# A change to a kernel

A Trainium2 kernel in raw Bass for eight cores. Each change is traced through the code before it is run; then its result is given, and at the end why.

## The inputs

From the reference program:

~~~python
kernel_name = 'mk_macaron_d1_jaxref_1024_4806f2'
def setup_inputs(seed: int = 0):
    np.random.seed(seed)
    _w = jnp.asarray
    def _L0_attn_setup():
        import jax, jax.numpy as jnp
        import numpy as np
        DIM = 1024
        NUM_HEADS = 16
        HEAD_DIM = DIM // NUM_HEADS
        EPS = 1e-06
        def _xavier(key, shape, gain=0.1):
            fan_in, fan_out = (shape[1], shape[0])
            limit = gain * np.sqrt(6.0 / (fan_in + fan_out))
            return jax.random.uniform(key, shape, jnp.float32, -limit, limit)
        def _phi(x):
            return jax.nn.elu(x) + 1.0
        key = jax.random.key(seed)
        kx, kq, kk, kv, ko = jax.random.split(key, 5)
        B, N = (4, 4096)
        return {'x': jax.random.normal(kx, (B, N, DIM), jnp.float32), 'Wq': _xavier(kq, (DIM, DIM)), 'bq': jnp.zeros((DIM,), jnp.float32), 'Wk': _xavier(kk, (DIM, DIM)), 'bk': jnp.zeros((DIM,), jnp.float32), 'Wv': _xavier(kv, (DIM, DIM)), 'bv': jnp.zeros((DIM,), jnp.float32), 'Wo': _xavier(ko, (DIM, DIM)), 'bo': jnp.zeros((DIM,), jnp.float32)}
    _L0_attn_in = _L0_attn_setup()
    def _L0_ffn_setup():
        import jax, jax.numpy as jnp
        import numpy as np
        key = jax.random.key(seed)
        kx, kw = jax.random.split(key)
        x = jax.random.normal(kx, (32, 4096, 1024), dtype=jnp.float32)
        weight = jax.random.normal(kw, (1024, 1024), dtype=jnp.float32) * 0.01
        return {'x': x, 'weight': weight}
    _L0_ffn_in = _L0_ffn_setup()
    _d = {
        "L0_attn_x": _L0_attn_in["x"],
        "L0_attn_Wq": _L0_attn_in["Wq"],
        "L0_attn_bq": _L0_attn_in["bq"],
        "L0_attn_Wk": _L0_attn_in["Wk"],
        "L0_attn_bk": _L0_attn_in["bk"],
        "L0_attn_Wv": _L0_attn_in["Wv"],
        "L0_attn_bv": _L0_attn_in["bv"],
        "L0_attn_Wo": _L0_attn_in["Wo"],
        "L0_attn_bo": _L0_attn_in["bo"],
        "L0_ffn_weight": _L0_ffn_in["weight"],
    }
    _x0 = _d["L0_attn_x"]
    _d["L0_attn_x"] = jax.random.normal(jax.random.fold_in(jax.random.key(seed), 1), (32, 2048, 1024), dtype=_x0.dtype)
    del _x0
    return _d
~~~

## The kernel

This version passes the check below. Lines that stand in the diff are not repeated here, as marked.

~~~python
import numpy as np
from contextlib import ExitStack
import concourse.bass as bass
import concourse.mybir as mybir
from concourse.bass_utils import run_bass_kernel_spmd
F32 = mybir.dt.float32
BF16 = mybir.dt.bfloat16
AF = mybir.ActivationFunctionType
ALU = mybir.AluOpType
NCORE = 8
SEQ_PER_CORE = 4
SEQ_LEN = 2048
D = 1024
P = 128
NJ = SEQ_LEN // P
NT = SEQ_PER_CORE * NJ
# ... lines 17 to 32 stand in the diff
    nc = bass.Bass("TRN2", target_bir_lowering=False)
    x = nc.dram_tensor("x", [SEQ_PER_CORE, SEQ_LEN, D], F32, kind="ExternalInput").ap()
    wqT = nc.dram_tensor("wqT", [D, D], F32, kind="ExternalInput").ap()
    wkT = nc.dram_tensor("wkT", [D, D], F32, kind="ExternalInput").ap()
    wvT = nc.dram_tensor("wvT", [D, D], F32, kind="ExternalInput").ap()
    woT = nc.dram_tensor("woT", [D, D], F32, kind="ExternalInput").ap()
    wfT = nc.dram_tensor("wfT", [D, D], F32, kind="ExternalInput").ap()
    bqc = nc.dram_tensor("bqc", [P, 8], F32, kind="ExternalInput").ap()
    bk = nc.dram_tensor("bk", [1, D], F32, kind="ExternalInput").ap()
    bvh = nc.dram_tensor("bvh", [2, D // 2], F32, kind="ExternalInput").ap()
# ... lines 43 to 49 stand in the diff
    with es:
        sb = lambda name, shape, dt: es.enter_context(nc.sbuf_tensor(name, shape, dt))
        sem = lambda name: es.enter_context(nc.semaphore(name))
# ... lines 53 to 81 stand in the diff
        bqs = sb("bqs", [P, 8], F32)
        bq1 = sb("bq1", [P, 8], F32)
        epsc = sb("epsc", [P, 1], F32)
        epsa = sb("epsa", [P, 1], F32)
        neg1 = sb("neg1", [P, 1], F32)
        st = sb("st", [P, 3, 2, 6], F32)
        mv1 = sb("mv1", [P, 2, 2], F32)
        mv2 = sb("mv2", [P, 2, 2], F32)
        mv3 = sb("mv3", [P, 2, 2], F32)
        ln1 = sb("ln1", [P, 2, 1], F32)
        ln2 = sb("ln2", [P, 2, 1], F32)
        ln3 = sb("ln3", [P, 2, 1], F32)
# ... lines 94 to 177 stand in the diff
            e.memset(epsa[:, :], ATT_EPS).then_inc(gMem, 1)
            e.memset(neg1[:, :], -1.0).then_inc(gMem, 1)
            e.memset(vb[:, :, HD:66], 1.0).then_inc(gMem, 1)
            e.wait_ge(sSw, 5)
# ... lines 182 to 191 stand in the diff
                                in_=bvh[1:2, :].broadcast_to([64, D // 2])).then_inc(gBias, 16)
                    e.dma_start(out=bob[:, :], in_=bo[0:1, :].broadcast_to([P, D])).then_inc(gBias, 16)
# ... lines 194 to 223 stand in the diff
            ins.then_inc(vC, 1)
            v.wait_ge(vC, vn[0])
        def bn_two(v, s, src):
            v.bn_stats(st[:, s, 0, :], src[:, 0:512])
            vsync(v, v.bn_stats(st[:, s, 1, :], src[:, 512:1024]))
        def aggr(v, s, mv):
# ... lines 230 to 278 stand in the diff
                for h in range(2):
                    if 0 <= i < NT:
                        if i == 0 and h == 0:
                            v.wait_ge(gBk, 16)
                            v.tensor_scalar(bk1[:, :], bk1[:, :], 1.0, None, ALU.add).then_inc(vBk, 1)
                            v.wait_ge(vBk, 1)
                        v.wait_ge(tK, 2 * i + h + 1)
                        v.tensor_tensor(kb[:, h * 512:(h + 1) * 512], pB[:, h, :],
# ... lines 287 to 348 stand in the diff
            e.activation(tmp, var, AF.Ln, bias=epsc[:, :]).then_inc(sC, 1)
            e.wait_ge(sC, sn[0])
            e.activation(dst, tmp, AF.Exp, scale=-0.5).then_inc(done, 1)
        def rden(e, den, dst, k):
            e.activation(dst, den, AF.Ln, bias=epsa[:, :]).then_inc(sLd, 1)
            e.wait_ge(sLd, k)
            e.activation(dst, dst, AF.Exp, scale=-1.0).then_inc(sRd, 1)
        @block.scalar
        def _(e):
            def rstd1(a):
                e.wait_ge(vMv1, a + 1)
                if a >= 2:
# ... lines 361 to 382 stand in the diff
                        e.wait_ge(vU1, f - 1)
                    rstd(e, mv2[:, f % 2, 1:2], ln2[:, f % 2, :], rs2[:, f % 2, :], sR2)
                if 0 <= i < NT:
                    e.wait_ge(vKb, 2 * i + 2)
# ... lines 387 to 417 stand in the diff
            return mm
        @block.tensor
# ... lines 420 to 449 stand in the diff
                        e.wait_ge(vQ, 2 * q)
                    if f == 0:
# ... lines 452 to 466 stand in the diff
                    if z % NJ == 0 and z > 0:
                        e.wait_ge(vKvz, z // NJ)
                    for hd in range(16):
                        r, c = HD * (hd % 2), hd // 2
                        mm = e.matmul(pKv[r:r + HD, c // 4, c % 4, :], ek[:, hd * HD:(hd + 1) * HD], vb[:, hd, :],
                                      start=(z % NJ == 0 and c % 4 == 0), stop=(z % NJ == NJ - 1 and c % 4 == 3),
                                      tile_position=(0, r), skip_group_check=True)
                    mm.then_inc(tKV, 1)
# ... lines 475 to 481 stand in the diff
                        e.wait_ge(vY2, t)
                    nb = upto(n + 1) if hasF else upto(n)
# ... lines 484 to 490 stand in the diff
                    if q == 0:
                        e.wait_ge(gWq, 128)
# ... lines 493 to 508 stand in the diff
                        e.wait_ge(gWv, 16)
                    if o >= 1:
                        e.wait_ge(vY3, o)
                    if i >= 1:
                        e.wait_ge(sV, 2 * i)
# ... lines 514 to 520 stand in the diff
                    e.wait_ge(vAt, 8 * (t // 4 + 1))
                    e.wait_ge(vKb, 2 * upto(i + 1))
# ... lines 523 to 531 stand in the diff
                    e.wait_ge(sV, 2 * upto(i + 1))
# ... lines 533 to 539 stand in the diff
def kernel(L0_attn_x, L0_attn_Wq, L0_attn_bq, L0_attn_Wk, L0_attn_bk,
           L0_attn_Wv, L0_attn_bv, L0_attn_Wo, L0_attn_bo, L0_ffn_weight):
    xs = np.ascontiguousarray(np.asarray(L0_attn_x, dtype=np.float32))
    wqT = np.ascontiguousarray(np.asarray(L0_attn_Wq, dtype=np.float32).T)
    wkT = np.ascontiguousarray(np.asarray(L0_attn_Wk, dtype=np.float32).T)
    wvT = np.ascontiguousarray(np.asarray(L0_attn_Wv, dtype=np.float32).T)
    woT = np.ascontiguousarray(np.asarray(L0_attn_Wo, dtype=np.float32).T)
    wfT = np.ascontiguousarray(np.asarray(L0_ffn_weight, dtype=np.float32).T)
    biases = {
        "bqc": np.ascontiguousarray(np.asarray(L0_attn_bq, dtype=np.float32).reshape(8, P).T),
        "bk": np.ascontiguousarray(np.asarray(L0_attn_bk, dtype=np.float32).reshape(1, D)),
        "bvh": np.ascontiguousarray(
            np.asarray(L0_attn_bv, dtype=np.float32).reshape(8, 2, HD).transpose(1, 0, 2).reshape(2, D // 2)),
        "bo": np.ascontiguousarray(np.asarray(L0_attn_bo, dtype=np.float32).reshape(1, D)),
    }
    nc = build_nc()
    in_maps = []
    for k in range(NCORE):
        m = {"x": np.ascontiguousarray(xs[k*SEQ_PER_CORE:(k+1)*SEQ_PER_CORE]),
             "wqT": wqT, "wkT": wkT, "wvT": wvT, "woT": woT, "wfT": wfT}
        m.update(biases)
        in_maps.append(m)
    res = run_bass_kernel_spmd(nc, in_maps, core_ids=list(range(NCORE)))
    return np.concatenate([np.asarray(res.results[k]["out"]) for k in range(NCORE)], axis=0)
~~~

## The check

Each version is built for the chip and then run in the instruction-level simulator with its race detector on. The run must end, and the outputs must be finite and agree with the reference within bounds. A version can fail by a data race, a semaphore race, a deadlock, NaN or inf, wrong values, a read of memory that it has not written, or a refusal by the build. The simulator fills memory that was never written with NaN and refuses most reads of bytes that still belong to an earlier tile. The race detector takes semaphore waits and drains, with what follows from them, as order. Queue order serves between TensorE's matmuls and transposes, except in the row-tile case below; on another engine it does not order a compute instruction's write after an earlier compute instruction's read, whatever the distance. It also counts as data races, when nothing orders them, two engines on one PSUM bank and 32-partition quadrant, reads included; two matmuls from different row tiles of one tiling mode into one bank and quadrant; and two Pool instructions in which different Q7 cores both read or both write the same 16 partitions, the cores being counted from each operand's start partition. A wait on an engine's compute instruction covers its earlier compute instructions. Most reads of SBUF or PSUM bytes last written under another tensor's name are refused, padding included.

## Change 1, to the kernel above

~~~diff
--- before.py
+++ after.py
@@ -17,16 +17,23 @@
 HD = 64
 LN_EPS = 1e-5
 ATT_EPS = 1e-6
-NX = 5
-NY = 4
-NU = 4
-LF = 3
-LX = LF + 2
-LQ = NJ
-LN = LQ + 1
-LA = LN + 3
+NX = 4
+NY = 3
+NXY = NX + NY
+NA = 6
+LF = 2
+LX = LF + 1
+LQ = 2
+LN = NJ + 1
+LA = LN + 4
 LO = LA + 2
+YALL = NT - 19
+NEND = NT + LQ - LN
 HEADS = ((0, 2), (3, 1))
+def ybuf(t):
+    return NX + t % NY if t < YALL else (t - YALL) % NXY
+def yuse(t):
+    return sum(ybuf(j) == ybuf(t) for j in range(t + 1))
 def upto(n):
     return min(max(n, 0), NT)
 def build_nc():
@@ -43,7 +50,6 @@
     bo = nc.dram_tensor("bo", [1, D], F32, kind="ExternalInput").ap()
     out = nc.dram_tensor("out", [SEQ_PER_CORE, SEQ_LEN, D], F32, kind="ExternalOutput").ap()
     y1scr = nc.dram_tensor("y1scr", [NT, P, D], F32, kind="Internal").ap()
-    u1scr = nc.dram_tensor("u1scr", [NT, P, D], BF16, kind="Internal").ap()
     def tok(ap3, t):
         return ap3[t // NJ, (t % NJ) * P:(t % NJ + 1) * P, :]
     es = ExitStack()
@@ -53,29 +59,24 @@
         sw = sb("sw", [P, 8, D], BF16)
         wk = sb("wk", [P, 8, D], BF16)
         wv = sb("wv", [P, 8, D], BF16)
-        wqo = sb("wqo", [P, 2, 8, D], BF16)
-        wq = wqo[:, 0, :, :]
-        wo = wqo[:, 1, :, :]
-        stg = wqo[:, :, :, :].rearrange("p w a b -> p (w a b)").bitcast(F32).rearrange("p (s n) -> p s n", n=D)
-        xt = sb("xt", [P, NX, D], F32)
-        u0 = sb("u0", [P, 2, D], BF16)
-        u0fm = sb("u0fm", [P, 2, 8, P], BF16)
-        u1 = sb("u1", [P, 2, D], BF16)
-        u1fm = sb("u1fm", [P, NU, 8, P], BF16)
+        wq = sb("wq", [P, 8, D], BF16)
+        wo = sb("wo", [P, 8, D], BF16)
+        xy = sb("xy", [P, NXY, D], F32)
+        u0 = sb("u0", [P, D], BF16)
+        u0fm = sb("u0fm", [P, 8, P], BF16)
+        u1 = sb("u1", [P, D], BF16)
+        u1fm = sb("u1fm", [P, 2, 4, 8, P], BF16)
         kb = sb("kb", [P, D], BF16)
         ek = sb("ek", [P, D], BF16)
         vb = sb("vb", [P, 2 * 8, 66], BF16)
-        u1q = sb("u1q", [P, 2, 4, 8, P], BF16)
-        eq = sb("eq", [P, 2, 512], BF16)
-        phiQ = sb("phiQ", [P, 4, 512], BF16)
+        att = sb("att", [P, NA, 8, 512], BF16)
+        stg = att[:, 0:4, :, :].rearrange("p g a b -> p (g a b)").bitcast(F32).rearrange("p (s n) -> p s n", n=D)
         rd = sb("rd", [P, 2, 512], F32)
-        attnfm = sb("attnfm", [P, 2, 8, 512], BF16)
-        yt = sb("yt", [P, NY, D], F32)
+        bz = rd[:, 0, :].rearrange("p (c e) -> p c e", e=HD)
         u2 = sb("u2", [P, D], BF16)
         u2fm = sb("u2fm", [P, 2, 8, P], BF16)
         kvz = sb("kvz", [P, 8, HD], BF16)
         zrep = sb("zrep", [P, 8, HD], BF16)
-        bz = sb("bz", [P, 8, HD], F32)
         bk1 = sb("bk1", [P, D], F32)
         bvb = sb("bvb", [P, 8, HD], F32)
         bob = sb("bob", [P, D], F32)
@@ -94,84 +95,75 @@
         rs1 = sb("rs1", [P, 2, 1], F32)
         rs2 = sb("rs2", [P, 2, 1], F32)
         rs3 = sb("rs3", [P, 2, 1], F32)
+        nm3 = sb("nm3", [P, 2, 1], F32)
         pA = es.enter_context(nc.psum_tensor("pA", [P, 2, 512], F32))
         pB = es.enter_context(nc.psum_tensor("pB", [P, 2, 512], F32))
         pC = es.enter_context(nc.psum_tensor("pC", [P, 2, 512], F32))
         pKV = es.enter_context(nc.psum_tensor("pKV", [P, 2, 512], F32))
         pKv = pKV[:, :, 0:264].rearrange("p b (c e) -> p b c e", e=66)
         flat = lambda ps: ps[:, :, :].rearrange("p b n -> p (b n)")
-        gMem, gBk, gBias = sem("gMem"), sem("gBk"), sem("gBias")
+        gMem, gBk, gBq, gBias = sem("gMem"), sem("gBk"), sem("gBq"), sem("gBias")
         gWq, gWk, gWv, gWo = sem("gWq"), sem("gWk"), sem("gWv"), sem("gWo")
         gStg = [sem(f"gStg{b}") for b in range(8)]
         sSw = sem("sSw")
         dX = [sem(f"dX{b}") for b in range(NX)]
-        dU0T = [sem(f"dU0T{b}") for b in range(2)]
-        dU1T = [sem(f"dU1T{b}") for b in range(NU)]
+        dU0T = sem("dU0T")
+        dU1T = [sem(f"dU1T{b}") for b in range(8)]
         dU2T = [sem(f"dU2T{b}") for b in range(2)]
         dY1o = [sem(f"dY1o{b}") for b in range(NX)]
-        dU1o = [sem(f"dU1o{b}") for b in range(NU)]
-        dY1i = [sem(f"dY1i{b}") for b in range(NY)]
-        dQi = [sem(f"dQi{b}") for b in range(8)]
-        dOut = [sem(f"dOut{b}") for b in range(NY)]
+        dY1i = [sem(f"dY1i{b}") for b in range(NXY)]
+        dOut = [sem(f"dOut{b}") for b in range(NXY)]
         vC, vBk, vMv1, vU0, vY1, vMv2, vU1 = [sem(n) for n in ("vC", "vBk", "vMv1", "vU0", "vY1", "vMv2", "vU1")]
         vBz, vKvz, vKb, vPhiK, vQ, vAt = [sem(n) for n in ("vBz", "vKvz", "vKb", "vPhiK", "vQ", "vAt")]
-        vYb, vY2, vMv3, vU2, vY3 = [sem(n) for n in ("vYb", "vY2", "vMv3", "vU2", "vY3")]
-        sC, sR1, sR2, sR3, sEK, sV, sEQ, sLd, sRd = [
-            sem(n) for n in ("sC", "sR1", "sR2", "sR3", "sEK", "sV", "sEQ", "sLd", "sRd")]
+        vYb, vY2, vMv3, vNm, vY3 = [sem(n) for n in ("vYb", "vY2", "vMv3", "vNm", "vY3")]
+        sC, sR1, sR2, sR3, sEK, sV, sEQ, sLd, sRd, sU2 = [
+            sem(n) for n in ("sC", "sR1", "sR2", "sR3", "sEK", "sV", "sEQ", "sLd", "sRd", "sU2")]
         tF, tKV, tK, tV, tN, tQ, tA, tF2 = [sem(n) for n in ("tF", "tKV", "tK", "tV", "tN", "tQ", "tA", "tF2")]
         block = es.enter_context(nc.Block())
         SLOTS = range(-LX, NT + LO)
         @block.sync
         def _(e):
             def load_x(a):
-                e.dma_start(out=xt[:, a % NX, :], in_=tok(x, a)).then_inc(dX[a % NX], 16)
+                e.dma_start(out=xy[:, a % NX, :], in_=tok(x, a)).then_inc(dX[a % NX], 16)
             def load_wf(c):
                 e.dma_start(out=stg[:, c, :], in_=wfT[c * P:(c + 1) * P, :]).then_inc(gStg[c], 16)
             load_x(0)
-            load_wf(0)
-            load_wf(1)
-            load_x(1)
-            for c in range(2, 6):
+            for c in range(8):
                 load_wf(c)
-            load_x(2)
-            load_wf(6)
-            load_wf(7)
-            load_x(3)
-            load_x(4)
+                if c in (1, 4, 6):
+                    load_x((1, 4, 6).index(c) + 1)
             for i in SLOTS:
                 f = i + LF
                 if 0 <= f < NT:
                     e.wait_ge(vU1, f + 1)
-                    if f >= NU:
-                        e.wait_ge(tV, 2 * (f - NU) + 2)
-                        e.wait_ge(dU1o[f % NU], 16 * (f // NU))
-                    e.dma_start(out=u1fm[:, f % NU, :, :], in_=u1[:, f % 2, :],
-                                transpose=True).then_inc(dU1T[f % NU], 16)
+                    if f >= 8:
+                        e.wait_ge(tQ, 8 * (f // 4 - 1))
+                    e.dma_start(out=u1fm[:, (f // 4) % 2, f % 4, :, :], in_=u1[:, :],
+                                transpose=True).then_inc(dU1T[f % 8], 16)
                 a = i + LX
                 if 0 <= a < NT:
                     e.wait_ge(vU0, a + 1)
-                    if a >= 2:
-                        e.wait_ge(tF, a - 1)
-                    e.dma_start(out=u0fm[:, a % 2, :, :], in_=u0[:, a % 2, :],
-                                transpose=True).then_inc(dU0T[a % 2], 16)
-                if NX <= a + 1 < NT:
-                    e.wait_ge(vU1, a + 2 - NX)
-                    e.wait_ge(dY1o[(a + 1) % NX], 16 * ((a + 1) // NX))
-                    load_x(a + 1)
+                    if a >= 1:
+                        e.wait_ge(tF, a)
+                    e.dma_start(out=u0fm[:, :, :], in_=u0[:, :], transpose=True).then_inc(dU0T, 16)
+                if NX <= a + 2 < NT:
+                    e.wait_ge(vU1, a + 3 - NX)
+                    e.wait_ge(dY1o[(a + 2) % NX], 16 * ((a + 2) // NX))
+                    load_x(a + 2)
                 o = i - LO
                 if 0 <= o < NT:
                     e.wait_ge(vY3, o + 1)
-                    e.dma_start(out=tok(out, o), in_=yt[:, o % NY, :]).then_inc(dOut[o % NY], 16)
+                    e.dma_start(out=tok(out, o), in_=xy[:, ybuf(o), :]).then_inc(dOut[ybuf(o)], 16)
                 t = i - LA
                 if 0 <= t < NT:
-                    e.wait_ge(vU2, t + 1)
+                    e.wait_ge(sU2, t + 1)
                     if t >= 2:
                         e.wait_ge(tF2, t - 1)
                     e.dma_start(out=u2fm[:, t % 2, :, :], in_=u2[:, :],
                                 transpose=True).then_inc(dU2T[t % 2], 16)
             e.wait_ge(vY3, NT)
-            for b in range(NY):
-                e.wait_ge(dOut[b], 16 * len(range(b, NT, NY)))
+            for b in range(NXY):
+                e.wait_ge(dOut[b], 16 * sum(ybuf(t) == b for t in range(NT)))
         @block.gpsimd
         def _(e):
             e.memset(epsc[:, :], LN_EPS).then_inc(gMem, 1)
@@ -182,10 +174,9 @@
             e.dma_start(out=wk[:, :, :], in_=wkT.rearrange("(c p) d -> p c d", p=P)).then_inc(gWk, 16)
             e.dma_start(out=bk1[:, :], in_=bk[0:1, :].broadcast_to([P, D])).then_inc(gBk, 16)
             e.dma_start(out=wv[:, :, :], in_=wvT.rearrange("(c p) d -> p c d", p=P)).then_inc(gWv, 16)
-            e.wait_ge(sSw, 8)
+            e.dma_start(out=bqs[:, :], in_=bqc[:, :]).then_inc(gBq, 16)
             for i in SLOTS:
-                if i == 2:
-                    e.dma_start(out=bqs[:, :], in_=bqc[:, :]).then_inc(gBias, 16)
+                if i == 6:
                     e.dma_start(out=bvb[0:64, :, :].rearrange("p c e -> p (c e)"),
                                 in_=bvh[0:1, :].broadcast_to([64, D // 2])).then_inc(gBias, 16)
                     e.dma_start(out=bvb[64:128, :, :].rearrange("p c e -> p (c e)"),
@@ -194,30 +185,25 @@
                 f = i + LF
                 if 0 <= f < NT:
                     e.wait_ge(vY1, f + 1)
-                    e.dma_start(out=y1scr[f], in_=xt[:, f % NX, :]).then_inc(dY1o[f % NX], 16)
-                    e.wait_ge(dU1T[f % NU], 16 * (f // NU + 1))
-                    e.dma_start(out=u1scr[f], in_=u1fm[:, f % NU, :, :].rearrange("p c n -> p (c n)")).then_inc(
-                        dU1o[f % NU], 16)
-                if 3 <= i < 11:
-                    c = i - 3
-                    e.dma_start(out=wq[:, c, :], in_=wqT[c * P:(c + 1) * P, :]).then_inc(gWq, 16)
+                    e.dma_start(out=y1scr[f], in_=xy[:, f % NX, :]).then_inc(dY1o[f % NX], 16)
+                if -1 <= i < 1:
+                    for c in range(4 * (i + 1), 4 * (i + 2)):
+                        e.dma_start(out=wq[:, c, :], in_=wqT[c * P:(c + 1) * P, :]).then_inc(gWq, 16)
+                if 8 <= i < 16:
+                    c = i - 8
                     for half, head in enumerate(HEADS[c % 2]):
                         head = 4 * (c // 2) + head
                         e.dma_start(out=wo[half * HD:(half + 1) * HD, c, :],
                                     in_=woT[head * HD:(head + 1) * HD, :]).then_inc(gWo, 16)
-                r = i - LQ + 4
-                if 0 <= r < NT:
-                    if r >= 8:
-                        e.wait_ge(tQ, 8 * (r // 4 - 1))
-                    e.wait_ge(dU1o[r % NU], 16 * (r // NU + 1))
-                    e.dma_start(out=u1q[:, (r // 4) % 2, r % 4, :, :].rearrange("p c n -> p (c n)"),
-                                in_=u1scr[r]).then_inc(dQi[r % 8], 16)
                 t = i - LA + 1
                 if 0 <= t < NT:
-                    if t >= NY:
-                        e.wait_ge(dOut[t % NY], 16 * (t // NY))
+                    b = ybuf(t)
+                    if b < NX:
+                        e.wait_ge(dY1o[b], 16 * (NT // NX))
+                    if yuse(t) >= 2:
+                        e.wait_ge(dOut[b], 16 * (yuse(t) - 1))
                     e.wait_ge(dY1o[t % NX], 16 * (t // NX + 1))
-                    e.dma_start(out=yt[:, t % NY, :], in_=y1scr[t]).then_inc(dY1i[t % NY], 16)
+                    e.dma_start(out=xy[:, b, :], in_=y1scr[t]).then_inc(dY1i[b], 16)
         vn = [0]
         def vsync(v, ins):
             vn[0] += 1
@@ -230,49 +216,68 @@
             return v.bn_aggr(mv, st[:, s, :, :].rearrange("p a b -> p (a b)"))
         def phi_q(v, q, k):
             c = 2 * (q % 4) + k
+            dst = att[:, (q // 4) % NA, c, :]
             v.wait_ge(sEQ, 2 * q + k + 1)
-            vsync(v, v.tensor_scalar(eq[:, k, :], eq[:, k, :], 1.0, None, ALU.min))
-            v.scalar_tensor_tensor(phiQ[:, (2 * q + k) % 4, :], pA[:, k, :], bq1[:, c:c + 1],
-                                   eq[:, k, :], ALU.add, ALU.max).then_inc(vQ, 1)
+            vsync(v, v.tensor_scalar(dst, dst, 1.0, None, ALU.min))
+            v.scalar_tensor_tensor(dst, pA[:, k, :], bq1[:, c:c + 1], dst, ALU.add, ALU.max).then_inc(vQ, 1)
+        def phi_k(v, i):
+            v.wait_ge(sEK, i + 1)
+            vsync(v, v.tensor_scalar(ek[:, :], ek[:, :], 1.0, None, ALU.min))
+            v.tensor_tensor(ek[:, :], ek[:, :], kb[:, :], ALU.max).then_inc(vPhiK, 1)
         def mult_attn(v, n, k):
+            num = (pB, pC)[k] if n < NEND else (pA, pKV)[k]
             v.wait_ge(sRd, 2 * n + k + 1)
-            v.tensor_tensor(attnfm[:, (n // 4) % 2, 2 * (n % 4) + k, :], (pB, pC)[k][:, 1, :], rd[:, k, :],
+            v.tensor_tensor(att[:, (n // 4) % NA, 2 * (n % 4) + k, :], num[:, 1, :], rd[:, k, :],
                             ALU.mult).then_inc(vAt, 1)
+        def kv_state(v, s):
+            v.wait_ge(tKV, NJ * (s + 1))
+            if s == 0:
+                v.wait_ge(gBias, 48)
+            if s >= 1:
+                v.wait_ge(tN, 2 * NJ * s)
+                v.wait_ge(vAt, 2 * NJ * s)
+            for b in range(2):
+                c4 = slice(4 * b, 4 * b + 4)
+                zb = pKv[:, b, :, HD:HD + 1].broadcast_to([P, 4, HD])
+                v.tensor_tensor(bz[:, c4, :], bvb[:, c4, :], zb, ALU.mult).then_inc(vBz, 1)
+                v.tensor_copy(zrep[:, c4, :], zb)
+                v.wait_ge(vBz, 2 * s + b + 1)
+                kv = v.tensor_tensor(kvz[:, c4, :], pKv[:, b, :, 0:HD], bz[:, c4, :], ALU.add)
+            kv.then_inc(vKvz, 1)
         @block.vector
         def _(v):
+            def norm0(a):
+                v.wait_ge(sR1, a + 1)
+                if a >= 1:
+                    v.wait_ge(dU0T, 16 * a)
+                v.tensor_scalar(u0[:, :], xy[:, a % NX, :], mv1[:, a % 2, 0:1], rs1[:, a % 2, :],
+                                ALU.subtract, ALU.mult).then_inc(vU0, 1)
             for i in SLOTS:
-                f, n, q = i + LF, i - LN, i - LQ
+                a, f, n, q, z, t, o = i + LX, i + LF, i - LN, i - LQ, i - 1, i - LA, i - LO
                 hasF, hasN, hasQ = 0 <= f < NT, 0 <= n < NT, 0 <= q < NT
-                if hasN and n >= 8:
-                    v.wait_ge(tA, 4 * (n // 4 - 1))
-                if hasN and hasF:
+                last = 0 <= z < NT and z % NJ == NJ - 1
+                if 0 <= a < NT:
+                    v.wait_ge(dX[a % NX], 16 * (a // NX + 1))
+                    bn_two(v, 0, xy[:, a % NX, :])
+                    if a >= 2:
+                        v.wait_ge(sR1, a - 1)
+                    aggr(v, 0, mv1[:, a % 2, :]).then_inc(vMv1, 1)
+                    if i < 0:
+                        norm0(a)
+                if hasN and not hasQ or hasN and hasF:
                     v.wait_ge(tN, 2 * n + 2)
                     mult_attn(v, n, 0)
                 if hasF:
                     v.wait_ge(tF, f + 1)
-                    v.scalar_tensor_tensor(xt[:, f % NX, :], flat(pA), 0.5, xt[:, f % NX, :],
+                    v.scalar_tensor_tensor(xy[:, f % NX, :], flat(pA), 0.5, xy[:, f % NX, :],
                                            ALU.mult, ALU.add).then_inc(vY1, 1)
-                if hasN and hasF:
+                if hasN and not hasQ or hasN and hasF:
                     mult_attn(v, n, 1)
-                z = i - 1
-                if 0 <= z < NT and z % NJ == NJ - 1:
-                    s = z // NJ
-                    v.wait_ge(tKV, z + 1)
-                    if s == 0:
-                        v.wait_ge(gBias, 64)
-                    if s >= 1:
-                        v.wait_ge(tN, 2 * NJ * s)
-                    for b in range(2):
-                        c4 = slice(4 * b, 4 * b + 4)
-                        zb = pKv[:, b, :, HD:HD + 1].broadcast_to([P, 4, HD])
-                        v.tensor_tensor(bz[:, c4, :], bvb[:, c4, :], zb, ALU.mult).then_inc(vBz, 1)
-                        v.tensor_copy(zrep[:, c4, :], zb)
-                        v.wait_ge(vBz, 2 * s + b + 1)
-                        kv = v.tensor_tensor(kvz[:, c4, :], pKv[:, b, :, 0:HD], bz[:, c4, :], ALU.add)
-                    kv.then_inc(vKvz, 1)
+                if last and hasF:
+                    kv_state(v, z // NJ)
                 if hasF:
                     v.wait_ge(vY1, f + 1)
-                    bn_two(v, 1, xt[:, f % NX, :])
+                    bn_two(v, 1, xy[:, f % NX, :])
                     if f >= 2:
                         v.wait_ge(sR2, f - 1)
                     aggr(v, 1, mv2[:, f % 2, :]).then_inc(vMv2, 1)
@@ -287,62 +292,45 @@
                                         bk1[:, h * 512:(h + 1) * 512], ALU.add).then_inc(vKb, 1)
                     if hasF and h == 0:
                         v.wait_ge(sR2, f + 1)
-                        if f >= 2:
-                            v.wait_ge(dU1T[(f - 2) % NU], 16 * ((f - 2) // NU + 1))
-                        v.tensor_scalar(u1[:, f % 2, :], xt[:, f % NX, :], mv2[:, f % 2, 0:1], rs2[:, f % 2, :],
+                        if f >= 1:
+                            v.wait_ge(dU1T[(f - 1) % 8], 16 * ((f - 1) // 8 + 1))
+                        v.tensor_scalar(u1[:, :], xy[:, f % NX, :], mv2[:, f % 2, 0:1], rs2[:, f % 2, :],
                                         ALU.subtract, ALU.mult).then_inc(vU1, 1)
-                a = i + LX
-                if 0 <= a < NT:
-                    v.wait_ge(dX[a % NX], 16 * (a // NX + 1))
-                    bn_two(v, 0, xt[:, a % NX, :])
-                    if a >= 2:
-                        v.wait_ge(sR1, a - 1)
-                    aggr(v, 0, mv1[:, a % 2, :]).then_inc(vMv1, 1)
+                if 0 <= a < NT and i >= 0:
+                    norm0(a)
                 if 0 <= i < NT:
-                    v.wait_ge(sEK, i + 1)
-                    vsync(v, v.tensor_scalar(ek[:, :], ek[:, :], 1.0, None, ALU.min))
-                    v.tensor_tensor(ek[:, :], ek[:, :], kb[:, :], ALU.max).then_inc(vPhiK, 1)
+                    phi_k(v, i)
                 if hasQ:
                     if q == 0:
+                        v.wait_ge(gBq, 16)
                         vsync(v, v.tensor_scalar(bq1[:, :], bqs[:, :], 1.0, None, ALU.add))
-                    if q >= 2:
-                        v.wait_ge(tN, 2 * (q - 1))
                     phi_q(v, q, 0)
-                if hasN and not hasF:
+                if hasN and hasQ and not hasF:
                     v.wait_ge(tN, 2 * n + 2)
                     mult_attn(v, n, 0)
                     mult_attn(v, n, 1)
-                if 0 <= a < NT:
-                    v.wait_ge(sR1, a + 1)
-                    if a >= 2:
-                        v.wait_ge(dU0T[a % 2], 16 * (a // 2))
-                    v.tensor_scalar(u0[:, a % 2, :], xt[:, a % NX, :], mv1[:, a % 2, 0:1], rs1[:, a % 2, :],
-                                    ALU.subtract, ALU.mult).then_inc(vU0, 1)
+                if last and not hasF:
+                    kv_state(v, z // NJ)
                 if hasQ:
                     phi_q(v, q, 1)
-                t = i - LA
                 if 0 <= t < NT:
-                    v.wait_ge(dY1i[t % NY], 16 * (t // NY + 1))
-                    v.tensor_tensor(yt[:, t % NY, :], yt[:, t % NY, :], bob[:, :], ALU.add).then_inc(vYb, 1)
+                    yb = xy[:, ybuf(t), :]
+                    v.wait_ge(dY1i[ybuf(t)], 16 * yuse(t))
+                    v.tensor_tensor(yb, yb, bob[:, :], ALU.add).then_inc(vYb, 1)
                     v.wait_ge(tA, t + 1)
                     v.wait_ge(vYb, t + 1)
-                    v.tensor_tensor(yt[:, t % NY, :], flat(pB), yt[:, t % NY, :], ALU.add).then_inc(vY2, 1)
+                    v.tensor_tensor(yb, flat(pB), yb, ALU.add).then_inc(vY2, 1)
                     v.wait_ge(vY2, t + 1)
-                    bn_two(v, 2, yt[:, t % NY, :])
+                    bn_two(v, 2, yb)
                     if t >= 2:
-                        v.wait_ge(sR3, t - 1)
+                        v.wait_ge(sU2, t - 1)
                     aggr(v, 2, mv3[:, t % 2, :]).then_inc(vMv3, 1)
-                o = i - LO
+                    v.wait_ge(vMv3, t + 1)
+                    v.tensor_scalar(nm3[:, t % 2, :], mv3[:, t % 2, 0:1], -1.0, None, ALU.mult).then_inc(vNm, 1)
                 if 0 <= o < NT:
                     v.wait_ge(tF2, o + 1)
-                    v.scalar_tensor_tensor(yt[:, o % NY, :], flat(pC), 0.5, yt[:, o % NY, :],
-                                           ALU.mult, ALU.add).then_inc(vY3, 1)
-                if 0 <= t < NT:
-                    v.wait_ge(sR3, t + 1)
-                    if t >= 1:
-                        v.wait_ge(dU2T[(t - 1) % 2], 16 * ((t - 1) // 2 + 1))
-                    v.tensor_scalar(u2[:, :], yt[:, t % NY, :], mv3[:, t % 2, 0:1], rs3[:, t % 2, :],
-                                    ALU.subtract, ALU.mult).then_inc(vU2, 1)
+                    yb = xy[:, ybuf(o), :]
+                    v.scalar_tensor_tensor(yb, flat(pC), 0.5, yb, ALU.mult, ALU.add).then_inc(vY3, 1)
         sn = [0]
         def rstd(e, var, tmp, dst, done):
             sn[0] += 1
@@ -361,22 +349,24 @@
                     e.wait_ge(vU0, a - 1)
                 rstd(e, mv1[:, a % 2, 1:2], ln1[:, a % 2, :], rs1[:, a % 2, :], sR1)
             def rdens(n):
+                x_, y_ = (pB, pC) if n < NEND else (pA, pKV)
                 e.wait_ge(tN, 2 * n + 1)
                 if n >= 1:
                     e.wait_ge(vAt, 2 * n)
-                rden(e, pB[:, 0, :], rd[:, 0, :], 2 * n + 1)
-                rden(e, pC[:, 0, :], rd[:, 1, :], 2 * n + 2)
+                rden(e, x_[:, 0, :], rd[:, 0, :], 2 * n + 1)
+                rden(e, y_[:, 0, :], rd[:, 1, :], 2 * n + 2)
             e.wait_ge(gMem, 4)
+            rstd1(0)
             for c in range(8):
                 e.wait_ge(gStg[c], 16)
                 e.sign(sw[:, c, :], stg[:, c, :]).then_inc(sSw, 1)
-                if c < 2:
-                    rstd1(c)
             for i in SLOTS:
-                f, n, q = i + LF, i - LN, i - LQ
+                a, f, n, q, t = i + LX, i + LF, i - LN, i - LQ, i - LA
                 hasF, hasN, hasQ = 0 <= f < NT, 0 <= n < NT, 0 <= q < NT
-                if hasN and hasF:
+                if hasN and not hasQ or hasN and hasF:
                     rdens(n)
+                if 1 <= a < NT:
+                    rstd1(a)
                 if hasF:
                     e.wait_ge(vMv2, f + 1)
                     if f >= 2:
@@ -387,31 +377,37 @@
                     if i >= 1:
                         e.wait_ge(tKV, i)
                     e.activation(ek[:, :], kb[:, :], AF.Exp, bias=neg1[:, :]).then_inc(sEK, 1)
-                a = i + LX
-                if 2 <= a < NT:
-                    rstd1(a)
                 if q == 0:
-                    e.wait_ge(gBias, 64)
+                    e.wait_ge(gBq, 16)
+                if hasQ and q % 4 == 0 and q // 4 >= NA:
+                    e.wait_ge(tA, 4 * (q // 4 - NA + 1))
                 for k in range(2):
                     if hasQ:
                         c = 2 * (q % 4) + k
                         e.wait_ge(tQ, 2 * q + k + 1)
-                        if q >= 1:
-                            e.wait_ge(vQ, 2 * q + k - 1)
-                        e.activation(eq[:, k, :], pA[:, k, :], AF.Exp, bias=bqs[:, c:c + 1]).then_inc(sEQ, 1)
-                    if k == 0 and hasN and not hasF:
+                        e.activation(att[:, (q // 4) % NA, c, :], pA[:, k, :], AF.Exp,
+                                     bias=bqs[:, c:c + 1]).then_inc(sEQ, 1)
+                    if k == 0 and hasN and hasQ and not hasF:
                         rdens(n)
                 if 0 <= i < NT:
+                    if i >= 1:
+                        e.wait_ge(tKV, i)
                     for h in range(2):
                         e.wait_ge(tV, 2 * i + h + 1)
                         e.copy(vb[:, 8 * h:8 * h + 8, 0:HD],
                                pC[:, h, :].rearrange("p (g e) -> p g e", e=HD)).then_inc(sV, 1)
-                t = i - LA
                 if 0 <= t < NT:
                     e.wait_ge(vMv3, t + 1)
-                    if t >= 2:
-                        e.wait_ge(vU2, t - 1)
                     rstd(e, mv3[:, t % 2, 1:2], ln3[:, t % 2, :], rs3[:, t % 2, :], sR3)
+                    e.wait_ge(sR3, t + 1)
+                    e.wait_ge(vNm, t + 1)
+                    sn[0] += 1
+                    e.activation(nm3[:, t % 2, :], nm3[:, t % 2, :], AF.Identity, scale=rs3[:, t % 2, :]).then_inc(sC, 1)
+                    e.wait_ge(sC, sn[0])
+                    if t >= 1:
+                        e.wait_ge(dU2T[(t - 1) % 2], 16 * ((t - 1) // 2 + 1))
+                    e.activation(u2[:, :], xy[:, ybuf(t), :], AF.Identity, bias=nm3[:, t % 2, :],
+                                 scale=rs3[:, t % 2, :]).then_inc(sU2, 1)
         def proj_half(e, dst, lhs, w_sb, h):
             for c in range(8):
                 mm = e.matmul(dst, lhs(c), w_sb[:, c, h * 512:(h + 1) * 512], start=(c == 0), stop=(c == 7))
@@ -420,30 +416,36 @@
         def _(e):
             def den_num(i, kb_done):
                 n, t, o = i - LN, i - LA, i - LO
+                X, Y = (pB, pC) if n < NEND else (pA, pKV)
                 e.wait_ge(vKvz, n // NJ + 1)
                 e.wait_ge(vQ, 2 * n + 2)
+                if n >= 1:
+                    e.wait_ge(vAt, 2 * n)
                 e.wait_ge(vKb, kb_done)
                 e.wait_ge(sV, 2 * upto(i))
-                if t >= 1:
-                    e.wait_ge(vY2, upto(t))
-                if o >= 1:
-                    e.wait_ge(vY3, upto(o))
-                c, b0, b1 = 2 * (n % 4), (2 * n) % 4, (2 * n + 1) % 4
+                if n < NEND:
+                    if t >= 1:
+                        e.wait_ge(vY2, upto(t))
+                    if o >= 1:
+                        e.wait_ge(vY3, upto(o))
+                g, c = (n // 4) % NA, 2 * (n % 4)
                 for bank, w in ((0, zrep), (1, kvz)):
-                    e.matmul(pB[0:HD, bank, :], w[0:HD, c, :], phiQ[0:HD, b0, :],
+                    e.matmul(X[0:HD, bank, :], w[0:HD, c, :], att[0:HD, g, c, :],
                              start=True, stop=True, tile_position=(0, 0))
-                    e.matmul(pC[HD:P, bank, :], w[HD:P, c, :], phiQ[HD:P, b0, :],
+                    e.matmul(Y[HD:P, bank, :], w[HD:P, c, :], att[HD:P, g, c, :],
                              start=True, stop=True, tile_position=(HD, HD))
-                    e.matmul(pB[HD:P, bank, :], w[0:HD, c + 1, :], phiQ[0:HD, b1, :],
+                    e.matmul(X[HD:P, bank, :], w[0:HD, c + 1, :], att[0:HD, g, c + 1, :],
                              start=True, stop=True, tile_position=(0, HD))
-                    e.matmul(pC[0:HD, bank, :], w[HD:P, c + 1, :], phiQ[HD:P, b1, :],
+                    e.matmul(Y[0:HD, bank, :], w[HD:P, c + 1, :], att[HD:P, g, c + 1, :],
                              start=True, stop=True, tile_position=(HD, 0)).then_inc(tN, 1)
             e.wait_ge(gMem, 4)
             for i in SLOTS:
-                f, n, q, t, o = i + LF, i - LN, i - LQ, i - LA, i - LO
+                f, n, q, t, o, z = i + LF, i - LN, i - LQ, i - LA, i - LO, i - 1
                 hasF, hasN, hasQ = 0 <= f < NT, 0 <= n < NT, 0 <= q < NT
+                if hasN and not hasQ:
+                    den_num(i, 2 * NT)
                 if hasF:
-                    e.wait_ge(dU0T[f % 2], 16 * (f // 2 + 1))
+                    e.wait_ge(dU0T, 16 * (f + 1))
                     if f >= 1:
                         e.wait_ge(vY1, f)
                     if q >= 1:
@@ -452,15 +454,14 @@
                         for c in range(8):
                             e.wait_ge(sSw, c + 1)
                             for h in range(2):
-                                mm = e.matmul(pA[:, h, :], u0fm[:, 0, c, :], sw[:, c, h * 512:(h + 1) * 512],
+                                mm = e.matmul(pA[:, h, :], u0fm[:, c, :], sw[:, c, h * 512:(h + 1) * 512],
                                               start=(c == 0), stop=(c == 7))
                     else:
                         for h in range(2):
-                            mm = proj_half(e, pA[:, h, :], lambda c: u0fm[:, f % 2, c, :], sw, h)
+                            mm = proj_half(e, pA[:, h, :], lambda c: u0fm[:, c, :], sw, h)
                             if h == 0 and hasN:
                                 den_num(i, 2 * i)
                     mm.then_inc(tF, 1)
-                z = i - 1
                 if 0 <= z < NT:
                     e.wait_ge(vPhiK, z + 1)
                     e.wait_ge(sV, 2 * z + 2)
@@ -475,7 +476,7 @@
                 if 0 <= i < NT:
                     if i == 0:
                         e.wait_ge(gWk, 16)
-                    e.wait_ge(dU1T[i % NU], 16 * (i // NU + 1))
+                    e.wait_ge(dU1T[i % 8], 16 * (i // 8 + 1))
                     if i >= 1:
                         e.wait_ge(vKb, 2 * i)
                     if t >= 1:
@@ -484,7 +485,7 @@
                     for h in range(2):
                         if nb >= 1:
                             e.wait_ge((sLd, vAt)[h], 2 * nb - 1)
-                        proj_half(e, pB[:, h, :], lambda c: u1fm[:, i % NU, c, :], wk, h).then_inc(tK, 1)
+                        proj_half(e, pB[:, h, :], lambda c: u1fm[:, (i // 4) % 2, i % 4, c, :], wk, h).then_inc(tK, 1)
                 if hasQ:
                     g = q // 4
                     e.wait_ge(vY1, upto(f + 1))
@@ -493,16 +494,16 @@
                     if q >= 1:
                         e.wait_ge(vQ, 2 * q)
                     if q % 4 == 0:
-                        for j in range(4):
-                            e.wait_ge(dQi[(q + j) % 8], 16 * ((q + j) // 8 + 1))
+                        for j in range(q, q + 4):
+                            e.wait_ge(dU1T[j % 8], 16 * (j // 8 + 1))
                 for k in range(2):
                     if hasQ:
                         c = 2 * (q % 4) + k
                         for kc in range(8):
-                            mm = e.matmul(pA[:, k, :], wq[:, kc, c * P:(c + 1) * P], u1q[:, g % 2, :, kc, :],
+                            mm = e.matmul(pA[:, k, :], wq[:, kc, c * P:(c + 1) * P], u1fm[:, g % 2, :, kc, :],
                                           start=(kc == 0), stop=(kc == 7))
                         mm.then_inc(tQ, 1)
-                    if k == 0 and hasN and not hasF:
+                    if k == 0 and hasN and hasQ and not hasF:
                         den_num(i, 2 * upto(i + 1))
                 if 0 <= i < NT:
                     if i == 0:
@@ -514,7 +515,8 @@
                     for h in range(2):
                         if n >= 0:
                             e.wait_ge((sLd, vAt)[h], 2 * n + 2)
-                        proj_half(e, pC[:, h, :], lambda c: u1fm[:, i % NU, c, :], wv, h).then_inc(tV, 1)
+                        proj_half(e, pC[:, h, :], lambda c: u1fm[:, (i // 4) % 2, i % 4, c, :], wv, h).then_inc(tV, 1)
+                nd = min(n + 1, NEND)
                 if 0 <= t < NT:
                     if t == 0:
                         e.wait_ge(gWo, 256)
@@ -523,9 +525,9 @@
                     if t >= 1:
                         e.wait_ge(vY2, t)
                     for h in range(2):
-                        e.wait_ge((sLd, vAt)[h], 2 * upto(n + 1) - 1)
+                        e.wait_ge((sLd, vAt)[h], 2 * nd - 1)
                         mm = proj_half(e, pB[:, h, :],
-                                       lambda c: attnfm[:, (t // 4) % 2, c, (t % 4) * P:(t % 4 + 1) * P], wo, h)
+                                       lambda c: att[:, (t // 4) % NA, c, (t % 4) * P:(t % 4 + 1) * P], wo, h)
                     mm.then_inc(tA, 1)
                 if 0 <= o < NT:
                     e.wait_ge(dU2T[o % 2], 16 * (o // 2 + 1))
@@ -533,7 +535,7 @@
                     if o >= 1:
                         e.wait_ge(vY3, o)
                     for h in range(2):
-                        e.wait_ge((sLd, vAt)[h], 2 * upto(n + 1))
+                        e.wait_ge((sLd, vAt)[h], 2 * nd)
                         mm = proj_half(e, pC[:, h, :], lambda c: u2fm[:, o % 2, c, :], sw, h)
                     mm.then_inc(tF2, 1)
     return nc
~~~

### Trace

**Step 1. The diff in order.** Constants become NX=4, NY=3, NXY=7, NA=6, LF=2, LX=3, LQ=2, LN=17, LA=21, LO=23, YALL=45, NEND=64+2-17=49.
- `u1scr`, `u1q`, `eq`, `phiQ` and `attnfm` go; `wq` and `wo` split.
- `xy` replaces `xt` and `yt`; `u0`, `u0fm` and `u1` become single; `u1fm` holds eight tiles.
- `att` carries Exp(Q), phi(Q) and the attention result; `stg` aliases `att`; `bz` aliases `rd`; `nm3` is new.
- Semaphores `gBq`, `dU0T`, `dU1T[8]`, `vNm`, `sU2` and others are resized or added.
- Sync and Pool get new load and reuse waits.
- Vector gets `phi_k`, `kv_state` and `norm0`; u2 moves to Scalar.
- PE's `den_num` writes pB/pC while n < 49, then pA/pKV.

**Step 2. Space.** Weights take 5·16384 = 81920 bytes and xy 28672. u0, u0fm and u1 take 6144, and u1fm 16384. kb and ek take 4096, vb 2112, att 49152, rd 4096. u2 and u2fm take 6144, kvz and zrep 2048. bk1, bvb and bob take 10240. The sum is 211008. The small tensors (bqs and bq1 64, three constants 12, st 144, mv 48, ln 24, rs 24, nm3 8) add 324, giving 211332. The Trainium skill's SBUF page gives about 208 KiB usable, 212992 bytes. It fits, with about 1.6 KB for padding.

**Step 3. Does `att` get overwritten while `sign` still reads `stg`?** stg is 32 KiB, `att[:, 0:4]`. Scalar's first write is the Exp for q=0 at slot 2, after `e.wait_ge(tQ, 1)`. At f=0 PE waited `sSw` up to 8, long before that tQ increment. The chain sign → sSw → PE → tQ → Scalar orders it. The tensor name is the same.

**Step 4. u0 and u1 single buffers.** `norm0(a)` waits `dU0T` 16a, and transpose a waits `tF` ≥ a. At slot 5, a=8 and f=7: F(7) waits dU0T 128, issued at slot 4. Transpose 8 then waits tF 8, which F(7) provides. No cycle. u1 at f waits for transpose f-1. u1fm at f=8 waits tQ ≥ 8, that is q=0..3, ending at slot 5, while f=8 is at slot 6. K and V of tiles 0..3 precede the last of those on PE. Group q=0 at slot 2 needs tiles 0..3, and tile 3 is made at slot 1. Closed.

**Step 5. x and y buffers.** `load_x(4)` at a=2 waits vU1 ≥ 1 and dY1o[0] ≥ 16, so buffer 0 is free. For y, t=45 uses buffer 0 at slot 65. Pool waits dY1o[0] ≥ 256 but not vU1 directly. At slot 64, t=44 (buffer 6) waited for the output of t=41, which follows vY3 ≥ 42 at Vector's slot 64, after the last u1 read at slot 61. Ordered.

**Step 6. att reuse and mult in place.** Exp at q=24 waits tA ≥ 4, that is t=0..3, ending at slot 24, against slot 26. `mult_attn` overwrites phi(Q) after Vector waited tN 2n+2, so den_num has finished reading.

**Step 7. bz inside rd.** `kv_state(s)` waits vAt ≥ 32s and tN ≥ 32s, so n=16s-1 has been consumed. The next rd write, rdens(16s), waits tN, which PE gives only after vKvz s+1. gBias now collects three DMAs, 48, and the wait says 48. bqs moved to gBq, waited on by both Scalar and Vector.

**Step 8. u2 on Scalar.** nm3 is written by Vector (vNm), rescaled on Scalar after sR3 and vNm, and used after sC. Reuse of mv3 and nm3 waits sU2 ≥ t-1. u2 waits for its previous transpose. Closed.

**Step 9. den_num after the bank switch.** hasQ ends at q=63, slot 65. At slot 66, n=49, and `if hasN and not hasQ: den_num(i, 2 * NT)` runs first with `X, Y = (pA, pKV)`. Is pA free? Its last use is Q at q=63, k=1, in bank 1. Scalar reads it in the Exp that raises sEQ to 128, and Vector reads it in `v.scalar_tensor_tensor(dst, pA[:, k, :], ...)`, which raises vQ to 128.

The waits in den_num(49) are:
- vKvz ≥ 4, from Vector's slot 64;
- `e.wait_ge(vQ, 2 * n + 2)` = 100, far below 128;
- `e.wait_ge(vAt, 2 * n)` = 98;
- vKb ≥ 128 and sV ≥ 128, both complete at slot 63.

The vY2 and vY3 waits are skipped because n is not below NEND.

**Step 10. Does vAt ≥ 98 cover it indirectly?** Vector's slot 65 (hasQ, not hasF) runs `phi_q(v, 63, 0)`, then mult_attn(48, 0) and (48, 1), which bring vAt to 98, and only then `phi_q(v, q, 1)`. Bank 0 is covered; bank 1 is not, since its read comes after the increment. On Scalar, rdens(48) lies between the two Exps, so sLd 98 also precedes the Exp of bank 1.

**Step 11. Do PE's slot 65 waits close it?** Q at q=63 waited vQ 126. A with t=44 waits vAt 96, vY2 44 (Vector's slot 64), and sLd and vAt 97. F2 with o=42 waits dU2T of tile 42 (u2 at slot 63), sV 128, vY3 42 (slot 64), then sLd and vAt 98. None reaches phi_q(63, 1). All of A, F2 and den_num's lines are printed, and no wait stands between den_num's bank 0 and bank 1 matmuls. So the den_num(49) matmuls into `X[..., 1, :]` = pA bank 1 have no order after Vector's and Scalar's reads of that bank. A and F2 take PE time in between, but time is not an order. PE next waits vQ 128 only at n=63.

**Step 12. pKV.** Its last reader, kv_state(3), increments vKvz to 4, and den_num waits for that. Row tile 0 writes only X and row tile 64 only Y, so row tiles do not share a bank.

**Step 13. Weighing.** Buffers, space and queues close, and no cycle was found. The switch to pA at n=49 leaves bank 1 unguarded: vQ is awaited to 100 where 128 is needed. The PSUM page says such bank sharing must be semaphore-guarded. A detector based on semaphore order should report a race on pA between TensorE's write and the Exp/phi reads, whatever the actual timing.

Verdict before the run: it fails with a data race (chance of passing: 6 in 100).

### Result

The version failed with a data race.

~~~text
PsumBankConflict: PSUM bank conflict (core 0): PE WRITE(pA) and the earlier DVE READ(pA) both use PSUM bank 1, partitions 0-31, and nothing orders them: the earlier instruction is DVE instruction #1518 and engine PE is only synchronized with DVE instructions through #1516.
Prior Instruction I-4549 : DVE TensorScalarPtr out=[dt.bfloat16@att_set+15872:[[24576, 128], [1, 512]]] in=[dt.float32@pA_set+512:[[1024, 128], [1, 512]], dt.float32@bq1_set+7:[[8, 128], [1, 1]], dt.bfloat16@att_set+15872:[[24576, 128], [1, 512]]] op0=AluOpType.add reverse0=False op1=AluOpType.max reverse1=False apply_transpose=False is_tensor_scalar_addr=False is_scalar_tensor_tensor=True is_tensor_tensor_scan=False negate_second_output=False  update:S[vQ]++1
Current Instruction I-16191 :  PE Matmult out=[dt.float32@pA_set+512:[[1024, 64], [1, 512]]] in=[dt.bfloat16@att_set+1024:[[24576, 64], [1, 512]], dt.bfloat16@kvz_set+128:[[512, 64], [1, 64]]] start_tensor_calc=True stop_tensor_calc=True tile_size=(64, 64) tile_position=(0, 0) 
~~~

## Trying a fix

Steps 9 to 11 found this. DVE #1518 is phi_q(63, 1) reading pA bank 1; #1516 is mult_attn(48, 1), reached by vAt 98. The PE write is den_num(49). A repair can make PE await vQ 128 from NEND on, which also covers Scalar's Exp.

~~~diff
--- before.py
+++ after.py
@@ -419,5 +419,5 @@
                 X, Y = (pB, pC) if n < NEND else (pA, pKV)
                 e.wait_ge(vKvz, n // NJ + 1)
-                e.wait_ge(vQ, 2 * n + 2)
+                e.wait_ge(vQ, 2 * n + 2 if n < NEND else 2 * NT)
                 if n >= 1:
                     e.wait_ge(vAt, 2 * n)
~~~

The wait on vQ 128 follows phi_q(63, 1), which itself waited for sEQ 128, so both readers of pA bank 1 precede den_num(49). All of Q finishes in slot 65 without needing slot 66, so no cycle arises, and no space is added. The pKV switch rests on vKvz 4. The remaining risk is a fault in the tail after slot 66, where xy buffers 0 to 3 become y buffers; their waits look closed. Chance of passing: 89 in 100.

The patched version passed the check.

The pass confirms that vQ at 128 orders both reads of pA bank 1 before `den_num(49)`, and that no second fault was hidden in the simulator; the patched version was not run on a chip. It cures the fault, and from n=50 on the count is already reached. No part of the change is given up. The forecast puts the takeover of xy buffers "after slot 66"; Pool's load for t=45 stands in slot 65.

## Why change 1 failed

The rule comes from the check and the Trainium skill's PSUM page: two engines on one PSUM bank and 32-partition quadrant need an order. The earlier kernel's `den_num` wrote only pB and pC, so its wait `e.wait_ge(vQ, 2 * n + 2)` needed to cover only phiQ.

The page makes an overlap a real collision on a chip, with wrong data or an error. Once vAt has reached 98, only the time of F2's second half and of `den_num`'s own bank 0 matmuls separates the accesses; whether they overlap on a chip was not tried.

The trace in hindsight. Steps 9 to 11 decided it, and they hold. The Scalar Exp read named beside the phi read is not in the message; by the printed waits it is a second unordered access, since the sLd and vAt counts that PE awaits are reached without it. The patched version orders it, as vQ 128 follows that Exp. The pass also supports the closures on space, cycles, `stg` over `att` and `bz` over `rd`, in the simulator.

To carry over. When a late phase redirects matmul output to a PSUM bank that another stage used, check that the waits before the first redirected matmul in that bank follow each reader's last access, directly or through another engine's semaphore; a wait sized for its operands that is reached before the last read, or a neighbour increment issued before the last read, does not free the bank.
